# A change to a kernel

A Trainium2 kernel in Tile for eight cores. Each change is traced through the code before it is run; then its result is given, and at the end why.

## The inputs

From the reference program:

~~~python
kernel_name = 'mk_adaln_d1_jaxref_r8_2b9be3'
~~~

The reference program's inputs, by name, type and shape, before any split over the cores:

~~~text
L0_attn_x: bfloat16 [8, 512, 128]
L0_attn_Wq: bfloat16 [128, 128]
L0_attn_bq: bfloat16 [128]
L0_attn_Wk: bfloat16 [128, 128]
L0_attn_bk: bfloat16 [128]
L0_attn_Wv: bfloat16 [128, 128]
L0_attn_bv: bfloat16 [128]
L0_attn_Wp: bfloat16 [128, 128]
L0_attn_bp: bfloat16 [128]
L0_ffn_shared_gate: bfloat16 [256, 128]
L0_ffn_shared_up: bfloat16 [256, 128]
L0_ffn_shared_down: bfloat16 [128, 256]
L0_ffn_gate_w: bfloat16 [8, 128, 256]
L0_ffn_up_w: bfloat16 [8, 128, 256]
L0_ffn_down_w: bfloat16 [8, 256, 128]
L0_ffn_router_w: bfloat16 [8, 128]
L0_ffn_routing_bias: bfloat16 [8]
L0_c: bfloat16 [8, 128]
L0_wmod: bfloat16 [128, 768]
~~~

## The kernel

This version passes the check below.

~~~python
import numpy as np
import ml_dtypes
import concourse.bass as bass
import concourse.tile as tile
from concourse import mybir
BF = mybir.dt.bfloat16
FH = mybir.dt.float16
F32 = mybir.dt.float32
ALU = mybir.AluOpType
ACTF = mybir.ActivationFunctionType
ET = mybir.EngineType
AX = mybir.AxisListType
NH = 16
DH = 8
NE = 8
EPS = 1e-5
NC_ = 4
BANKS = {"S": 3, "y": 1, "m": 1, "P": 4, "sl": 4, "sk": 99}
def input_shard_spec():
    b = ("core_a", "core_b", "hbm")
    return {"L0_attn_x": (b, None, None), "L0_c": (b, None)}
def _consts():
    ident = np.eye(128, dtype=np.float32)
    hm = (np.arange(128)[:, None] // DH == np.arange(NH)[None, :]).astype(np.float32)
    iota = np.broadcast_to(np.arange(NE, dtype=np.float32)[None, :], (128, NE))
    b = np.concatenate([ident, hm, iota], axis=1).astype(ml_dtypes.bfloat16)
    return np.concatenate([ident.astype(np.float16).view(np.uint16), b.view(np.uint16)], axis=1).view(ml_dtypes.bfloat16)
LAT = {"T": 190.0, "A": 190.0, "V": 140.0, "G": 80.0, "D": 1800.0}
SAME = {"T": 0.0, "A": 120.0, "V": 130.0, "G": 60.0, "D": 0.0}
LOOK = {"V": 1200.0}
BOUND = 70.0
NWARM = 75
WSTEP = 107.0
XS = ("dma", "dma", "pe", "pe")
XE = ("V", "V", "V", "V")
HP_ = ("VGV", "VGV", "VVV", "VVV")
UM = ("VVV", "VVV", "AAA", "AAA")
SLACK = 60.0
class Buf:
    def __init__(self, tag, make):
        self.tag, self.make, self.users, self.t = tag, make, [], None
    def __getitem__(self, k):
        if self.t is None:
            self.t = self.make()
        return self.t[k]
class Plan:
    def __init__(self):
        self.ops = []
        self.lastw = {}
        self.readers = {}
    def op(self, e, dur, fn, r="", w="", p=0.0, bufs=(), at=0.0):
        o = dict(i=len(self.ops), w=w, e=e, dur=dur, fn=fn, p=p, bufs=list(bufs), at=at, deps=set())
        for n in r.split():
            assert n in self.lastw, n
            o["deps"].add(self.lastw[n])
            self.readers.setdefault(n, []).append(o["i"])
        for n in w.split():
            if n in self.lastw:
                o["deps"].add(self.lastw[n])
            o["deps"].update(x for x in self.readers.get(n, ()) if x != o["i"])
            self.lastw[n] = o["i"]
            self.readers[n] = []
        o["deps"].discard(o["i"])
        for b in o["bufs"]:
            b.users.append(o["i"])
        self.ops.append(o)
        return o
    def run(self, look=150.0):
        ops = self.ops
        n = len(ops)
        fin = [None] * n
        sta = [None] * n
        free = dict.fromkeys("TAVGD", 0.0)
        slots = {t: [0.0] * k for t, k in BANKS.items()}
        held = {}
        left = {}
        for o in ops:
            for b in o["bufs"]:
                left[id(b)] = len(b.users)
        todo = {e: [o for o in ops if o["e"] == e] for e in "TAVGD"}
        order = []
        def ready(o):
            t = o["at"]
            for d in o["deps"]:
                if fin[d] is None:
                    return None
                de = ops[d]["e"]
                t = max(t, fin[d] + (SAME[de] if de == o["e"] else LAT[de]))
            for b in o["bufs"]:
                if id(b) not in held:
                    if not slots[b.tag]:
                        return None
                    t = max(t, min(slots[b.tag]))
            return t
        while len(order) < n:
            best = None
            for e in "DTAVG":
                c = []
                for o in todo[e]:
                    t = ready(o)
                    if t is not None:
                        c.append((max(t, free[e]), o["p"], o["i"], o))
                if not c:
                    continue
                t0 = min(x[0] for x in c)
                c.sort(key=lambda z: (z[1], z[2]))
                x = next(z for z in c if z[0] <= t0 + look)
                if e in LOOK:
                    u = next((z for z in c if z[0] <= t0 + LOOK[e]), x)
                    if u[1] < -50000:
                        x = u
                for z in c:
                    if z[0] + (z[3]["dur"](z[0]) if callable(z[3]["dur"]) else z[3]["dur"]) <= x[0] + (SLACK if x[1] < -50000 else 0.0):
                        x = z
                        break
                if best is None or x[0] < best[0]:
                    best = x
            assert best is not None, "planner deadlock"
            t, _, _, o = best
            d = o["dur"](t) if callable(o["dur"]) else o["dur"]
            sta[o["i"]], fin[o["i"]] = t, t + d
            free[o["e"]] = t + d
            todo[o["e"]].remove(o)
            order.append(o)
            for b in o["bufs"]:
                if id(b) not in held:
                    s = min(slots[b.tag])
                    slots[b.tag].remove(s)
                    held[id(b)] = 0.0
                held[id(b)] = max(held[id(b)], t + d + LAT[o["e"]])
                left[id(b)] -= 1
                if left[id(b)] == 0:
                    slots[b.tag].append(held[id(b)])
        order.sort(key=lambda o: (sta[o["i"]], o["i"]))
        self.sta, self.fin = sta, fin
        return order
def mmc(n):
    return lambda t: n * (0.835 if t < 4930 else 0.425 if t < 8350 else 0.515)
def kernel(tc, ins, outs):
    nc = tc.nc
    out = outs[0]
    V, A, T, G, S = nc.vector, nc.scalar, nc.tensor, nc.gpsimd, nc.sync
    cst = nc.inline_tensor(_consts(), name="cst")
    pl = Plan()
    op = pl.op
    with (
        tc.sbuf_pool(name="w", bufs=1) as wp,
        tc.sbuf_pool(name="s", bufs=4) as sp,
        tc.sbuf_pool(name="pt", bufs=4) as pp,
        tc.tile_pool(name="dram", bufs=1, space=bass.MemoryType.DRAM) as dp,
        tc.psum_pool(name="ps", bufs=3) as ps,
        tc.psum_pool(name="ps1", bufs=1) as ps1,
    ):
        def sb(shape, dt, name):
            return wp.tile(shape, dt, name=name)
        x = sb([128, 4, 128], BF, "x")
        w4 = sb([128, 4, 128], BF, "w4")
        ct = sb([128, 1], BF, "ct")
        cs = sb([128, 280], BF, "cs")
        wmod = sb([128, 768], BF, "wmod")
        b4 = sb([128, 4], BF, "b4")
        bb = sb([128, 4], F32, "bb")
        rw = sb([8, 128], BF, "rw")
        rbb = sb([128, 8], BF, "rbb")
        gw = sb([128, 9, 256], BF, "gw")
        uw = sb([128, 9, 256], BF, "uw")
        dw = sb([128, 9, 2, 128], BF, "dw")
        sg = sb([128, 2, 128], BF, "sg")
        su = sb([128, 2, 128], BF, "su")
        sd = sb([128, 256], BF, "sd")
        mhalf = sb([128, 4], F32, "mhalf")
        eb = sb([128, 4], F32, "eb")
        onesh = sb([128, 128], FH, "onesh")
        vaug = sb([128, 4, NH, 9], FH, "vaug")
        identh = cs[:, 0:128].bitcast(FH)
        ident = cs[:, 128:256]
        hm = cs[:, 256:272]
        iota = cs[:, 272:280]
        every = [sb([128, 8, 128], BF, "every%d" % c) for c in range(NC_)]
        cc = []
        def ps_buf(tag, shape, dt, name):
            pool = ps if tag == "S" else ps1
            return Buf(tag, lambda: pool.tile(shape, dt, name=name, tag=tag))
        def load(eng, dst, src, name, at):
            op("D", 0.0, lambda: eng.dma_start(out=dst, in_=src), w=name, at=at, p=len(pl.ops))
        dmas = [
            (S, x[:], ins["L0_attn_x"][0].rearrange("(p j) c -> p j c", j=4), "x", 2230),
            (A, wmod[:], ins["L0_wmod"][:, :], "wmod", 3000),
            (S, ct[:], ins["L0_c"].rearrange("a k -> k a"), "ct", 3000),
            (A, cs[:], cst[:, :], "cs", 3350),
            (S, w4[:, 0], ins["L0_attn_Wq"][:, :], "wq", 3700),
            (S, w4[:, 1], ins["L0_attn_Wk"][:, :], "wk", 4050),
            (G, b4[:, 0:1], ins["L0_attn_bq"][:].unsqueeze(1), "bq", 3900),
            (G, b4[:, 1:2], ins["L0_attn_bk"][:].unsqueeze(1), "bk", 4050),
            (S, w4[:, 2], ins["L0_attn_Wv"][:, :], "wv", 4400),
            (S, w4[:, 3], ins["L0_attn_Wp"][:, :], "wp", 4800),
            (S, b4[:, 2:3], ins["L0_attn_bv"][:].unsqueeze(1), "bv", 5200),
            (S, b4[:, 3:4], ins["L0_attn_bp"][:].unsqueeze(1), "bp", 5600),
            (S, sg[:], ins["L0_ffn_shared_gate"].rearrange("(p i) h -> p i h", i=2), "sg", 6200),
            (S, su[:], ins["L0_ffn_shared_up"].rearrange("(p i) h -> p i h", i=2), "su", 6600),
            (S, sd[:], ins["L0_ffn_shared_down"][:, :], "sd", 7000),
            (S, rw[:], ins["L0_ffn_router_w"][:, :], "rw", 7400),
            (S, rbb[:], ins["L0_ffn_routing_bias"][:].partition_broadcast(128), "rbb", 7800),
            (S, gw[:, 0:8], ins["L0_ffn_gate_w"].rearrange("e h i -> h e i"), "gw", 9800),
            (S, uw[:, 0:8], ins["L0_ffn_up_w"].rearrange("e h i -> h e i"), "uw", 11400),
            (S, dw[:, 0:8], ins["L0_ffn_down_w"].rearrange("e (p i) h -> p e i h", i=2), "dw", 13000),
        ]
        for eng, dst, src, nm, at in dmas:
            eng.dma_start(out=dst, in_=src)
            op("D", 0.0, lambda: None, w=nm, at=at - 1800.0, p=-1e7)
        zz = sb([128, 128], BF, "zz")
        warm = ps_buf("y", [128, 128], F32, "warm")
        op("V", 40, lambda: V.memset(zz[:], 0.0), w="zz", at=300, p=-1e6)
        for i in range(NWARM):
            op("T", mmc(128), lambda: T.matmul(warm[:, 0:128], zz[:], zz[:], start=True, stop=True), r="zz", bufs=[warm], at=300 + WSTEP * i, p=1e9)
        P0 = -1000.0
        k_ = [P0]
        def nxt():
            k_[0] += 1
            return k_[0]
        e1 = sb([128, 1], F32, "e1")
        cT = sb([128, 2], BF, "cT")
        sw = sb([128, 4, 128], FH, "sw")
        al = sb([128, 4], F32, "al")
        wT = sb([128, 4, 128], FH, "wT")
        mod = sb([128, 6], F32, "mod")
        op("G", 31, lambda: G.memset(mhalf[:], -0.5), w="mhalf", at=2500, p=nxt())
        op("G", 31, lambda: G.memset(eb[:], float(np.exp(-1.0))), w="eb", at=2500, p=nxt())
        op("A", 94, lambda: A.activation(e1[:], ct[:], ACTF.Exp, scale=-1.0), r="ct", w="e1", p=nxt())
        st1 = sb([128, 4, 6], F32, "st1")
        mv1 = sb([128, 4, 2], F32, "mv1")
        rs1 = [sb([128, 2], F32, "rs1_%d" % g) for g in range(2)]
        for g in range(2):
            for j in (2 * g, 2 * g + 1):
                op("V", 202, lambda j=j: V.bn_stats(st1[:, j], x[:, j]), r="x", w="st1%d" % j, p=nxt())
            for j in (2 * g, 2 * g + 1):
                op("V", 75, lambda j=j: V.bn_aggr(mv1[:, j], st1[:, j]), r="st1%d" % j, w="mv1%d" % j, p=nxt())
            op("G", 175, lambda g=g: G.tensor_scalar(rs1[g][:], mv1[:, 2 * g : 2 * g + 2, 1], EPS, None, ALU.add), r="mv1%d mv1%d" % (2 * g, 2 * g + 1), w="rs1%d" % g, p=nxt())
            op("G", 664, lambda g=g: G.tensor_tensor(rs1[g][:], rs1[g][:], mhalf[:, 0:2], ALU.pow), r="mhalf", w="rs1%d" % g, p=nxt())
        op("V", 69, lambda: V.tensor_scalar(e1[:], e1[:], 1.0, None, ALU.add), w="e1", p=P0 - 10)
        op("V", 75, lambda: V.reciprocal(e1[:], e1[:]), w="e1", p=P0 - 9)
        op("V", 69, lambda: V.tensor_scalar(cT[:, 0:1], ct[:], e1[:], None, ALU.mult), r="ct e1", w="cT", p=P0 - 8)
        op("V", 69, lambda: V.scalar_tensor_tensor(cT[:, 1:2], ct[:], e1[:], cT[:, 0:1], ALU.mult, ALU.subtract), r="ct e1", w="cT", p=P0 - 7)
        for i, n_ in enumerate("qk"):
            op("A", 200, lambda i=i: A.activation(sw[:, i], w4[:, i], ACTF.Sign), r="w" + n_, w="sw" + n_, p=nxt())
        op("G", 125, lambda: G.tensor_copy(bb[:, 0:2], b4[:, 0:2]), r="bq bk", w="bbqk", p=nxt() + 1)
        op("V", 335, lambda: V.tensor_reduce(al[:, 0:2], w4[:, 0:2], AX.X, ALU.add, apply_absolute_value=True), r="wq wk", w="alqk", p=-900)
        op("V", 70, lambda: V.tensor_scalar(al[:, 0:2], al[:, 0:2], 1.0 / 128, None, ALU.mult), w="alqk", p=-900)
        wtp = ps_buf("S", [128, 4, 512], FH, "wtp")
        for i in range(2):
            op("T", mmc(128), lambda i=i: T.transpose(wtp[:, 0, i * 128 : (i + 1) * 128], sw[:, i], identh), r="sw%s cs" % "qk"[i], w="wtp%d" % i, bufs=[wtp], p=nxt())
        op("A", 264, lambda: A.copy(wT[:, 0:2].rearrange("p a b -> p (a b)"), wtp[:, 0, 0:256]), r="wtp0 wtp1", w="wTqk", bufs=[wtp], p=nxt())
        mps = ps_buf("S", [128, 2, 512], F32, "mps")
        def f_mps():
            for i in range(6):
                T.matmul(mps[:, 0, 2 * i : 2 * i + 2], wmod[:, i * 128 : (i + 1) * 128], cT[:], start=True, stop=True)
        op("T", 170, f_mps, r="cT wmod", w="mps", bufs=[mps], p=nxt())
        op("V", 77, lambda: V.tensor_reduce(mod[:], mps[:, 0, 0:12].rearrange("p (i z) -> p i z", z=2), AX.X, ALU.add), r="mps", w="mod", bufs=[mps], p=nxt())
        op("V", 70, lambda: V.tensor_scalar(mod[:, 1::3], mod[:, 1::3], 1.0, None, ALU.add), w="mod", p=nxt())
        op("A", 200, lambda: A.activation(sw[:, 2], w4[:, 2], ACTF.Sign), r="wv", w="swv", p=nxt())
        vtp = ps_buf("m", [128, 256], FH, "vtp")
        op("T", mmc(128), lambda: T.transpose(vtp[:, 0:128], sw[:, 2], identh), r="swv cs", w="vtp", bufs=[vtp], p=nxt())
        nm1 = sb([128, 1], F32, "nm1")
        op("V", 70, lambda: V.scalar_tensor_tensor(nm1[:], mv1[:, 3:4, 0], -1.0, rs1[1][:, 1:2], ALU.mult, ALU.mult), r="mv13 rs11", w="nm1", p=nxt())
        xn = [sb([128, 128], FH, "xn1_%d" % j) for j in range(4)]
        op("A", 387, lambda: A.activation(xn[3][:], x[:, 3], ACTF.Identity, scale=rs1[1][:, 1:2], bias=nm1[:]), r="x rs11 nm1", w="xn3", p=nxt())
        for j in range(3):
            op("V", 223, lambda j=j: V.tensor_scalar(xn[j][:], x[:, j], mv1[:, j, 0:1], rs1[j // 2][:, j % 2 : j % 2 + 1], ALU.subtract, ALU.mult),
               r="x mv1%d rs1%d" % (j, j // 2), w="xn%d" % j, p=nxt())
        op("A", 158, lambda: A.copy(wT[:, 2], vtp[:, 0:128]), r="vtp", w="wTv", bufs=[vtp], p=nxt() + 20)
        hTs = [sb([128, 256], FH, "hT%d" % i) for i in range(2)]
        tps = [ps_buf("S", [128, 2, 1024], FH, "tp1_%d" % i) for i in range(2)]
        def tpa(i):
            return tps[i][:, 0]
        for j in range(4):
            op("T", mmc(128), lambda j=j: T.transpose(tpa(j // 2)[:, (j % 2) * 128 : (j % 2) * 128 + 128], xn[j][:], identh),
               r="xn%d cs" % j, w="tp1%d" % j, bufs=[tps[j // 2]], p=nxt())
        op("V", 319, lambda: V.tensor_scalar(hTs[0][:], tpa(0)[:, 0:256], mod[:, 1:2], mod[:, 0:1], ALU.mult, ALU.add),
           r="tp10 tp11 mod", w="hT0", bufs=[tps[0]], p=nxt())
        op("A", 451, lambda: A.activation(hTs[1][:], tpa(1)[:, 0:256], ACTF.Identity, scale=mod[:, 1:2], bias=mod[:, 0:1]),
           r="tp12 tp13 mod", w="hT1", bufs=[tps[1]], p=nxt())
        q0 = sb([128, 128], FH, "q0")
        q1 = sb([128, 384], FH, "q1")
        ks = [sb([128, 256], FH, "k%d" % i) for i in range(2)]
        kp0 = ps_buf("S", [128, 2, 512], F32, "kp0")
        qp0 = ps_buf("S", [128, 2, 512], F32, "qp0")
        op("T", mmc(256), lambda: T.matmul(kp0[:, 0, 0:256], wT[:, 1], hTs[0][:], start=True, stop=True), r="wTqk hT0", w="kp0", bufs=[kp0], p=nxt())
        op("T", mmc(128), lambda: T.matmul(qp0[:, 0, 0:128], wT[:, 0], hTs[0][:, 0:128], start=True, stop=True), r="wTqk hT0", w="qp0", bufs=[qp0], p=nxt())
        op("A", 451, lambda: A.activation(ks[0][:], kp0[:, 0, 0:256], ACTF.Identity, scale=al[:, 1:2], bias=bb[:, 1:2]), r="kp0 alqk bbqk", w="k0", bufs=[kp0], p=nxt())
        op("V", 319, lambda: V.tensor_scalar(q0[:], qp0[:, 0, 0:128], al[:, 0:1], bb[:, 0:1], ALU.mult, ALU.add), r="qp0 alqk bbqk", w="q0", bufs=[qp0], p=nxt())
        kp1 = ps_buf("S", [128, 2, 512], F32, "kp1")
        qp1 = ps_buf("m", [128, 512], F32, "qp1")
        op("T", mmc(256), lambda: T.matmul(kp1[:, 0, 0:256], wT[:, 1], hTs[1][:], start=True, stop=True), r="wTqk hT1", w="kp1", bufs=[kp1], p=nxt())
        op("A", 451, lambda: A.activation(ks[1][:], kp1[:, 0, 0:256], ACTF.Identity, scale=al[:, 1:2], bias=bb[:, 1:2]), r="kp1 alqk bbqk", w="k1", bufs=[kp1], p=nxt())
        op("G", 283, lambda: G.memset(vaug[:, :, :, 8:9], 1.0), w="va0 va1", at=3000, p=nxt())
        op("G", 135, lambda: G.memset(onesh[:], 1.0), w="onesh", at=3000, p=nxt())
        vps = ps_buf("m", [128, 512], F32, "vps")
        def f_v(i):
            for s in (2 * i, 2 * i + 1):
                T.matmul(vps[:, s * 128 : (s + 1) * 128], hTs[s // 2][:, (s % 2) * 128 : (s % 2) * 128 + 128], wT[:, 2], start=True, stop=True)
        for i in range(2):
            op("T", mmc(256), lambda i=i: f_v(i), r="wTv hT%d" % i, w="vps%d" % i, bufs=[vps], p=500 + i)
        for i in range(2):
            op("V", 331, lambda i=i: V.tensor_copy(vaug[:, 2 * i : 2 * i + 2, :, 0:8], vps[:, i * 256 : (i + 1) * 256].rearrange("p (s h d) -> p s h d", s=2, h=NH)),
               r="vps0 vps1", w="va%d" % i, bufs=[vps], p=500 + i)
        def f_q1():
            T.matmul(qp1[:, 0:128], wT[:, 0], hTs[0][:, 128:256], start=True, stop=True)
            T.matmul(qp1[:, 128:384], wT[:, 0], hTs[1][:], start=True, stop=True)
        op("T", mmc(384), f_q1, r="wTqk hT0 hT1", w="qp1", bufs=[qp1], p=-100)
        op("V", 590, lambda: V.tensor_scalar(q1[:], qp1[:, 0:384], al[:, 0:1], bb[:, 0:1], ALU.mult, ALU.add), r="qp1 alqk bbqk", w="q1a q1b", bufs=[qp1], p=-440 + 45)
        qma = sb([128, NH, 128], FH, "qma")
        qmb = sb([128, NH, 384], FH, "qmb")
        for h in range(NH):
            op("V", 163, lambda h=h: V.tensor_scalar(qma[:, h], q0[:], hm[:, h : h + 1], None, ALU.mult), r="q0 cs", w="qa%d" % h, p=-450 + 10 * h if h < 4 else 10 * h)
        op("G", 2900, lambda: G.memset(qmb[:].bitcast(F32), 0.0), w=" ".join("qb%d" % h for h in range(NH)), at=2900, p=-600)
        for h in range(NH):
            op("D", 600, lambda h=h: S.dma_start(out=qmb[DH * h : DH * h + DH, h], in_=q1[DH * h : DH * h + DH, :]), r="q1a q1b", w="qb%d" % h, p=5000 + 10 * h)
        q2 = sb([128, 512], BF, "q2")
        k2 = sb([128, 512], BF, "k2")
        mx = sb([16, 2], F32, "mx")
        vb = sb([16, 1], F32, "vb")
        vbh = sb([16, 1], BF, "vbh")
        ones16 = sb([16, 128], BF, "ones16")
        unsafe = sb([128, 1], mybir.dt.int32, "unsafe")
        yfb = sb([128, 4, 128], FH, "yfb")
        FP = 6000.0
        op("G", 30, lambda: G.memset(ones16[:], 1.0), w="ones16", at=5000, p=FP)
        op("G", 240, lambda: G.memset(yfb[:].bitcast(F32), 0.0), w="yfb", at=5000, p=FP + 5)
        op("G", 380, lambda: G.tensor_tensor(q2[:, 0:128], q0[:], q0[:], ALU.mult), r="q0", w="q2a", p=FP)
        op("G", 1000, lambda: G.tensor_tensor(q2[:, 128:512], q1[:], q1[:], ALU.mult), r="q1a q1b", w="q2b", p=FP + 1)
        for i in range(2):
            op("G", 650, lambda i=i: G.tensor_tensor(k2[:, i * 256 : i * 256 + 256], ks[i][:], ks[i][:], ALU.mult), r="k%d" % i, w="k2%d" % i, p=FP)
        for i, (src, rr) in enumerate(((q2, "q2a q2b"), (k2, "k20 k21"))):
            nb = ps_buf("m", [128, 512], F32, "nb%d" % i)
            op("T", lambda t: 220 + mmc(512)(t), lambda src=src, nb=nb: T.matmul(nb[0:16, :], hm, src[:], start=True, stop=True), r="cs " + rr, w="nb%d" % i, bufs=[nb], p=FP)
            op("V", 602, lambda nb=nb, i=i: V.reduce_max(mx[:, i : i + 1], nb[0:16, :], AX.X), r="nb%d" % i, w="mx%d" % i, bufs=[nb], p=FP)
        op("V", 70, lambda: V.tensor_tensor(vb[:], mx[:, 0:1], mx[:, 1:2], ALU.mult), r="mx0 mx1", w="vb", p=FP)
        op("V", 70, lambda: V.tensor_scalar(vb[:], vb[:], 1.0 / (DH * BOUND * BOUND), None, ALU.mult), w="vb", p=FP)
        op("V", 70, lambda: V.tensor_tensor(vb[:], vb[:], vb[:], ALU.mult), w="vb", p=FP)
        op("V", 70, lambda: V.tensor_tensor(vbh[:], vb[:], vb[:], ALU.mult), r="vb", w="vbh", p=FP)
        nf = ps_buf("m", [128, 512], F32, "nf")
        op("T", 250, lambda: T.matmul(nf[:, 0:1], ones16[:], vbh[:], start=True, stop=True), r="ones16 vbh", w="nf", bufs=[nf], p=FP)
        ok = sb([128, 1], F32, "ok")
        op("V", 70, lambda: V.tensor_scalar(ok[:], nf[:, 0:1], 1.0, None, ALU.is_lt), r="nf", w="ok", bufs=[nf], p=FP)
        op("V", 70, lambda: V.tensor_scalar(unsafe[:], ok[:], -1.0, 1.0, ALU.mult, ALU.add), r="ok", w="unsafe", p=FP)
        def f_guard():
            rv = nc.values_load(unsafe[0:1, 0:1], min_val=0, max_val=1)
            with tc.If(rv > 0):
                for j in range(4):
                    with tc.For_i(0, NH) as h:
                        qh = sb([128, 128], FH, "fb_q%d" % j)
                        dd = sb([128, 512], F32, "fb_d%d" % j)
                        pt = sb([128, 512], FH, "fb_p%d" % j)
                        mr = sb([128, 2], F32, "fb_m%d" % j)
                        V.tensor_scalar(qh[:], q0[:] if j == 0 else q1[:, j * 128 - 128 : j * 128], hm[:, bass.ds(h, 1)], None, ALU.mult)
                        sp_ = ps1.tile([128, 512], F32, name="fb_s%d" % j, tag="m")
                        for i in range(2):
                            T.matmul(sp_[:, i * 256 : i * 256 + 256], qh[:], ks[i][:], start=True, stop=True)
                        V.reduce_max(mr[:, 0:1], sp_[:], AX.X)
                        V.tensor_scalar(dd[:], sp_[:], mr[:, 0:1], -(DH ** -0.5), ALU.subtract, ALU.mult)
                        G.tensor_tensor(dd[:], eb[:, 0:1].to_broadcast([128, 512]), dd[:], ALU.pow)
                        V.reduce_sum(mr[:, 1:2], dd[:], AX.X)
                        V.reciprocal(mr[:, 1:2], mr[:, 1:2])
                        V.tensor_scalar(pt[:], dd[:], mr[:, 1:2], None, ALU.mult)
                        tp_ = ps1.tile([128, 4, 256], FH, name="fb_t%d" % j, tag="m")
                        for i in range(4):
                            T.transpose(tp_[:, i, 0:128], pt[:, i * 128 : i * 128 + 128], identh)
                        p2 = sb([128, 4, 128], FH, "fb_pt%d" % j)
                        V.tensor_copy(p2[:], tp_[:, :, 0:128])
                        yp_ = ps1.tile([128, 512], F32, name="fb_y%d" % j, tag="m")
                        for i in range(4):
                            T.matmul(yp_[:, 0:8], p2[:, i], vaug[:, i, bass.ds(h, 1), 0:8].rearrange("p a d -> p (a d)"), start=(i == 0), stop=(i == 3))
                        V.tensor_copy(yfb[:, j, bass.ds(h * DH, DH)], yp_[:, 0:8])
        op("T", 500, lambda: None, r="unsafe", w="gT", p=FP)
        op("A", 100, lambda: None, r="unsafe", w="gA", p=FP)
        op("G", 500, lambda: None, r="unsafe", w="gG", p=FP)
        op("V", 500, f_guard, r="unsafe eb cs q0 q1a q1b k0 k1 va0 va1 gT gA gG", w="yfb", p=FP)
        LP = 1000.0
        gabp = sb([128, 2], F32, "gabp")
        dga = sb([128, 128], FH, "dga")
        dgb = sb([128, 128], FH, "dgb")
        s2 = sb([128, 2], F32, "s2")
        apg = sb([128, 1], F32, "apg")
        wpg = sb([128, 128], FH, "wpg")
        gbB = sb([128, 128], F32, "gbB")
        rwT = sb([128, 8], BF, "rwT")
        gg = mod[:, 2::3]
        op("V", 70, lambda: V.tensor_scalar(s2[:], gg, 0.0, 2.0, ALU.is_ge, ALU.mult), r="mod", w="s2", p=LP)
        gf = sb([128, 2], F32, "gf")
        op("V", 70, lambda: V.scalar_tensor_tensor(gf[:], gg, -1.0, gg, ALU.mult, ALU.max), r="mod", w="gf", p=LP)
        op("V", 70, lambda: V.tensor_scalar(gf[:], gf[:], 0.25, None, ALU.max), w="gf", p=LP)
        op("V", 70, lambda: V.scalar_tensor_tensor(gf[:], s2[:], -1.0, gf[:], ALU.add, ALU.mult), r="s2", w="gf", p=LP)
        op("V", 70, lambda: V.tensor_copy(bb[:, 2:4], b4[:, 2:4]), r="bv bp", w="bbvp", p=LP)
        op("V", 335, lambda: V.tensor_reduce(al[:, 2:4], w4[:, 2:4], AX.X, ALU.add, apply_absolute_value=True), r="wv wp", w="alvp", p=LP)
        op("V", 70, lambda: V.tensor_scalar(al[:, 2:4], al[:, 2:4], 1.0 / 128, None, ALU.mult), w="alvp", p=LP)
        op("V", 70, lambda: V.tensor_tensor(apg[:], al[:, 3:4], gf[:, 0:1], ALU.mult), r="alvp gf", w="apg", p=LP)
        op("A", 200, lambda: A.activation(sw[:, 3], w4[:, 3], ACTF.Sign), r="wp", w="swp", p=-600)
        op("V", 163, lambda: V.tensor_scalar(wpg[:], sw[:, 3], apg[:], None, ALU.mult), r="swp apg", w="wpg", p=LP)
        op("V", 70, lambda: V.tensor_tensor(gabp[:, 0:1], gf[:, 0:1], bb[:, 3:4], ALU.mult), r="gf bbvp", w="gabp0", p=LP)
        op("V", 70, lambda: V.tensor_copy(gabp[:, 1:2], gf[:, 1:2]), r="gf", w="gabp1", p=LP - 1)
        op("V", 163, lambda: V.tensor_scalar(dgb[:], identh, gabp[:, 1:2], None, ALU.mult), r="gabp1 cs", w="dgb", p=LP - 1)
        op("V", 163, lambda: V.tensor_scalar(dga[:], identh, gabp[:, 0:1], None, ALU.mult), r="gabp0 cs", w="dga", p=LP)
        t2 = ps_buf("m", [128, 128], F32, "t2")
        op("T", mmc(128), lambda: T.matmul(t2[:, 0:128], onesh[:], dgb[:], start=True, stop=True), r="onesh dgb", w="t2", bufs=[t2], p=LP - 1)
        op("V", 198, lambda: V.tensor_copy(gbB[:], t2[:, 0:128]), r="t2", w="gbB", bufs=[t2], p=LP)
        t3 = ps_buf("m", [128, 1024], BF, "t3")
        def f_t3(i):
            T.transpose(t3[:, i * 128 : (i + 1) * 128], sg[:, i], ident)
            T.transpose(t3[:, 256 + i * 128 : 256 + (i + 1) * 128], su[:, i], ident)
            T.transpose(t3[:, 512 + i * 128 : 512 + (i + 1) * 128], sd[:, i::2], ident)
            if i == 1:
                T.transpose(t3[:, 768:776], rw[:], ident[0:8, 0:8])
        for i in range(2):
            op("T", mmc(384 + 100 * i), lambda i=i: f_t3(i), r="sg su sd rw cs", w="t3", bufs=[t3], p=LP + 1)
        op("V", 198, lambda: V.tensor_copy(dw[:, 8].rearrange("p i h -> p (i h)"), t3[:, 512:768]), r="t3", w="dw8", bufs=[t3], p=LP + 2)
        op("V", 198, lambda: V.tensor_copy(gw[:, 8], t3[:, 0:256]), r="t3", w="gw8", bufs=[t3], p=LP + 3)
        op("V", 198, lambda: V.tensor_copy(uw[:, 8], t3[:, 256:512]), r="t3", w="uw8", bufs=[t3], p=LP + 3)
        op("V", 70, lambda: V.tensor_copy(rwT[:], t3[:, 768:776]), r="t3", w="rwT", bufs=[t3], p=LP + 3)
        t1 = ps_buf("m", [128, 256], FH, "t1")
        op("T", mmc(128), lambda: T.transpose(t1[:, 0:128], wpg[:], identh), r="wpg cs", w="t1", bufs=[t1], p=LP + 4)
        op("V", 192, lambda: V.tensor_scalar(wT[:, 3], t1[:, 0:128], al[:, 2:3], None, ALU.mult), r="t1 alvp", w="wTp", bufs=[t1], p=LP + 4)
        op("V", 192, lambda: V.scalar_tensor_tensor(dga[:], t1[:, 0:128], bb[:, 2:3], dga[:], ALU.mult, ALU.add), r="t1 bbvp", w="dga", bufs=[t1], p=LP + 4)
        for e in (8, 0, 1, 2, 3, 4, 5, 6, 7):
            op("G", 625, lambda e=e: G.tensor_tensor(dw[:, e], dw[:, e], gbB[:].unsqueeze(1).to_broadcast([128, 2, 128]), ALU.mult),
               r="gbB dw" if e < 8 else "gbB", w="dw8" if e == 8 else "dw_%d" % e, p=20000 + e)
        scale = DH ** -0.5
        HP = 4
        def attention(c, base):
            yb = ps_buf("y", [128, NH, 9], F32, "y%d" % c)
            for hg in range(NH // HP):
                for s2 in range(2):
                    t = hg * 2 + s2
                    p = base + 1000 * t
                    Sb = ps_buf("S", [128, 2, 512], F32, "S%d_%d" % (c, t))
                    Pb = Buf("P", lambda c=c: pp.tile([128, 2, HP, 128], BF, name="P"))
                    def f_s(Sb=Sb, hg=hg, s2=s2):
                        q_ = (qma if c == 0 else qmb)[:, HP * hg : HP * hg + HP]
                        if c:
                            q_ = q_[:, :, (c - 1) * 128 : c * 128]
                        for b in range(2):
                            T.matmul(Sb[:, b].rearrange("p (h t) -> p h t", h=HP), ks[s2][:, b * 128 : b * 128 + 128], q_, start=True, stop=True)
                    def f_e(Sb=Sb, Pb=Pb):
                        A.activation(Pb[:].rearrange("p a b c -> p (a b c)"), Sb[:].rearrange("p a b -> p (a b)"), ACTF.Exp, scale=scale)
                    def f_av(Pb=Pb, hg=hg, s2=s2):
                        for b in range(2):
                            for i in range(HP):
                                T.matmul(
                                    yb[:, HP * hg + i],
                                    Pb[:, b, i],
                                    vaug[:, 2 * s2 + b, HP * hg + i],
                                    start=(hg == 0 and s2 == 0 and b == 0 and i == 0),
                                    stop=(hg == NH // HP - 1 and s2 == 1 and b == 1 and i == HP - 1),
                                    skip_group_check=True,
                                )
                    qs_ = " ".join("q%s%d" % ("a" if c == 0 else "b", HP * hg + i) for i in range(HP))
                    tk = "%d_%d" % (c, t)
                    op("T", mmc(1024), f_s, r="k%d %s" % (s2, qs_), w="S" + tk, bufs=[Sb], p=p)
                    op("A", 904, f_e, r="S" + tk, w="P" + tk, bufs=[Sb, Pb], p=p)
                    op("T", 205, f_av, r="P%s va%d" % (tk, s2), w="y%d" % c, bufs=[Pb, yb], p=p + 500)
            return yb
        def post(c, yb, p):
            ys = sb([128, NH], F32, "ysum%d" % c)
            yn = sb([128, 128], FH, "yn%d" % c)
            C = str(c)
            mt = "y" if c == NC_ - 1 else "m"
            op("V", 170, lambda: V.reciprocal(ys[:], yb[:, :, 8]), r="y" + C, w="ys" + C, bufs=[yb], p=p)
            op("V", 202, lambda: V.tensor_tensor(yn[:].rearrange("p (h d) -> p h d", h=NH), yb[:, :, 0:8], ys[:].unsqueeze(2).to_broadcast([128, NH, 8]), ALU.mult),
               r="ys%s y%s" % (C, C), w="yn" + C, bufs=[yb], p=p)
            op("V", 190, lambda: V.copy_predicated(yn[:], unsafe[:].to_broadcast([128, 128]), yfb[:, c]), r="unsafe yfb", w="yn" + C, p=p)
            ytp = ps_buf(mt, [128, 256], FH, "ytp" + C)
            yT = sb([128, 128], FH, "yT" + C)
            op("T", mmc(128), lambda: T.transpose(ytp[:, 0:128], yn[:], identh), r="yn%s cs" % C, w="ytp" + C, bufs=[ytp], p=p)
            op("V", 131, lambda: V.tensor_copy(yT[:], ytp[:, 0:128]), r="ytp" + C, w="yT" + C, bufs=[ytp], p=p)
            pps = ps_buf(mt, [128, 128], F32, "pps" + C)
            def f_p():
                T.matmul(pps[:, 0:128], ident, x[:, c], start=True, stop=False)
                T.matmul(pps[:, 0:128], onesh[:], dga[:], start=False, stop=False)
                T.matmul(pps[:, 0:128], yT[:], wT[:, 3], start=False, stop=True)
            op("T", mmc(384), f_p, r="yT%s x onesh dga wTp cs" % C, w="pps" + C, bufs=[pps], p=p)
            xc = sb([128, 128], F32, "xc_" + C)
            st = sb([128, 6], F32, "st2" + C)
            mv = sb([128, 2], F32, "mv2" + C)
            rs = sb([128, 1], F32, "rs2" + C)
            op("V", 198, lambda: V.bn_stats(st[:], pps[:, 0:128]), r="pps" + C, w="st" + C, bufs=[pps], p=p)
            op("V", 75, lambda: V.bn_aggr(mv[:], st[:]), r="st" + C, w="mv" + C, p=p)
            op("V", 70, lambda: V.tensor_scalar(rs[:], mv[:, 1:2], EPS, None, ALU.add), r="mv" + C, w="rs" + C, p=p)
            op("G", 505, lambda: G.tensor_tensor(rs[:], rs[:], mhalf[:, 0:1], ALU.pow), r="mhalf", w="rs" + C, p=p)
            x2 = sb([128, 128], FH, "x2_" + C)
            op("V", 192, lambda: V.tensor_scalar(xc[:], pps[:, 0:128], mv[:, 0:1], None, ALU.subtract), r="pps%s mv%s" % (C, C), w="xc" + C, bufs=[pps], p=p)
            op("V", 130, lambda: V.tensor_scalar(x2[:], xc[:], rs[:], None, ALU.mult), r="xc%s rs%s" % (C, C), w="x2" + C, p=p)
            tp = ps_buf(mt, [128, 256], FH, "tp2" + C)
            h2 = sb([128, 128], FH, "h2T" + C)
            op("T", mmc(128), lambda: T.transpose(tp[:, 0:128], x2[:], identh), r="x2%s cs" % C, w="tp" + C, bufs=[tp], p=p)
            op("V", 252, lambda: V.tensor_scalar(h2[:], tp[:, 0:128], mod[:, 4:5], mod[:, 3:4], ALU.mult, ALU.add), r="tp%s mod" % C, w="h2" + C, bufs=[tp], p=p)
            lps = ps_buf(mt, [128, 128], F32, "lps" + C)
            op("T", 30, lambda: T.matmul(lps[:, 0:8], h2[:], rwT[:], start=True, stop=True), r="h2%s rwT" % C, w="lps" + C, bufs=[lps], p=p)
            lg = sb([128, 8], F32, "lg" + C)
            m8 = sb([128, 8], F32, "m8" + C)
            i8 = sb([128, 8], mybir.dt.uint32, "i8" + C)
            i2 = sb([128, 2], F32, "i2" + C)
            ex = sb([128, 2], F32, "ex" + C)
            sm = sb([128, 1], F32, "sm" + C)
            mn = sb([128, 1], F32, "mn" + C)
            w0 = sb([128, 8], FH, "w0" + C)
            w1 = sb([128, 8], FH, "w1" + C)
            op("V", 77, lambda: V.tensor_tensor(lg[:], lps[:, 0:8], rbb[:], ALU.add), r="lps%s rbb" % C, w="lg" + C, bufs=[lps], p=p)
            op("V", 77, lambda: V.max(m8[:], lg[:]), r="lg" + C, w="m8" + C, p=p)
            op("G", 670, lambda: G.tensor_tensor(ex[:], eb[:, 0:2], m8[:, 0:2], ALU.pow), r="eb m8" + C, w="ex" + C, p=p)
            op("V", 77, lambda: V.max_index(i8[:], m8[:], lg[:]), r="m8%s lg%s" % (C, C), w="i8" + C, p=p + 1)
            op("V", 70, lambda: V.tensor_copy(i2[:], i8[:, 0:2]), r="i8" + C, w="i2" + C, p=p + 1)
            op("V", 131, lambda: V.tensor_scalar(w1[:], iota, i2[:, 1:2], None, ALU.is_equal), r="cs i2" + C, w="w1" + C, p=p + 1)
            op("V", 138, lambda: V.scalar_tensor_tensor(w0[:], iota, i2[:, 0:1], w1[:], ALU.is_equal, ALU.subtract), r="cs i2%s w1%s" % (C, C), w="w0" + C, p=p + 1)
            op("V", 75, lambda: V.scalar_tensor_tensor(sm[:], ex[:, 0:1], 2.0, ex[:, 1:2], ALU.add, ALU.add), r="ex" + C, w="sm" + C, p=p)
            op("V", 75, lambda: V.reciprocal(sm[:], sm[:]), w="sm" + C, p=p)
            op("V", 75, lambda: V.scalar_tensor_tensor(mn[:], ex[:, 1:2], 1.0, sm[:], ALU.add, ALU.mult), r="ex%s sm%s" % (C, C), w="mn" + C, p=p)
            op("V", 138, lambda: V.scalar_tensor_tensor(w0[:], w0[:], mn[:], w1[:], ALU.mult, ALU.add), r="mn%s w1%s" % (C, C), w="w0" + C, p=p)
            xs = sb([128, 8, 128], BF, "xs" + C)
            if XS[c] == "pe":
                bps = ps_buf("S", [128, 8, 128], F32, "bps" + C)
                def f_b(g):
                    for i in range(4):
                        e = g * 4 + i
                        T.matmul(bps[:, e], w0[:, e : e + 1].to_broadcast([128, 128]), identh, start=True, stop=True)
                for g in range(2):
                    op("T", mmc(512), lambda g=g: f_b(g), r="cs w0" + C, w="bps%s%d" % (C, g), bufs=[bps], p=p)
                for g in range(2):
                    op("V", 602, lambda g=g: V.tensor_tensor(xs[:, 4 * g : 4 * g + 4], bps[:, 4 * g : 4 * g + 4], h2[:].unsqueeze(1).to_broadcast([128, 4, 128]), ALU.mult),
                       r="bps%s%d h2%s" % (C, g, C), w="xs%s%d" % (C, g), bufs=[bps], p=p + g)
            else:
                wtb = ps_buf(mt, [128, 256], FH, "wtb" + C)
                wt = sb([8, 128], BF, "wt" + C)
                wB = sb([128, 8, 128], BF, "wB" + C)
                wd = dp.tile([8, 128], BF, name="wd" + C)
                op("T", 60, lambda: T.transpose(wtb[0:8, 0:128], w0[:], identh), r="cs w0" + C, w="wtb" + C, bufs=[wtb], p=p)
                op("V", 131, lambda: V.tensor_copy(wt[:], wtb[0:8, 0:128]), r="wtb" + C, w="wt" + C, bufs=[wtb], p=p)
                op("D", 600, lambda: S.dma_start(out=wd[:, :], in_=wt[:]), r="wt" + C, w="wd" + C, p=0)
                op("D", 1400, lambda: S.dma_start(out=wB[:], in_=wd[:, :].partition_broadcast(128)), r="wd" + C, w="wB" + C, p=0)
                for g in range(2):
                    if XE[c] == "V":
                        op("V", 335, lambda g=g: V.tensor_tensor(xs[:, 4 * g : 4 * g + 4], wB[:, 4 * g : 4 * g + 4], h2[:].unsqueeze(1).to_broadcast([128, 4, 128]), ALU.mult),
                           r="wB%s h2%s" % (C, C), w="xs%s%d" % (C, g), p=p + 3000 + g)
                    else:
                        ts = ["xs%s%d_%d" % (C, g, k) for k in range(2)]
                        for k in range(2):
                            e = 4 * g + 2 * k
                            op("G", 640, lambda e=e: G.tensor_tensor(xs[:, e : e + 2], wB[:, e : e + 2], h2[:].unsqueeze(1).to_broadcast([128, 2, 128]), ALU.mult),
                               r="wB%s h2%s" % (C, C), w=ts[k], p=p + 3000 + g)
                        op("D", 0, lambda: None, r=" ".join(ts), w="xs%s%d" % (C, g), at=-9e9, p=-1e9)
            return (xc, mv), h2, xs
        def ffn(c, x1, h2, xs, p):
            C = str(c)
            last = c == NC_ - 1
            groups = ((8,), (0, 1, 2, 3), (4, 5, 6, 7))
            hd = sb([128, 9, 2, 128], BF, "hd" + C)
            us = sb([128, 9, 2, 128], BF, "us" + C)
            fin = "P%d_7" % (NC_ - 1)
            o = 0
            hdt = []
            for u, es in enumerate(groups):
                m = len(es)
                w = m * 256
                pu = p + 20 * u
                tk = "%s%d" % (C, u)
                def f_mm(dst, wt, rhs, es=es):
                    for a, e in enumerate(es):
                        for i in range(2):
                            T.matmul(dst()[:, a, i], wt[:, 8, i * 128 : (i + 1) * 128] if e == 8 else wt[:, e, i::2], rhs(e), start=True, stop=True)
                def buf(nm, m=m, tk=tk):
                    return ps_buf("S", [128, 4, 2, 128], F32, nm + "p" + tk)
                def flat(a, m=m):
                    return a[:, 0:m].rearrange("p a i t -> p (a i t)")
                hsl = lambda t, o=o, m=m: t[:, o : o + m].rearrange("p a i t -> p (a i t)")
                o += m
                xr = "" if es[0] == 8 else "xs%s%d" % (C, u - 1)
                ub = buf("U")
                um = UM[c][u]
                op("T", mmc(w), lambda ub=ub, f_mm=f_mm: f_mm(lambda: ub[:], uw, lambda e: h2[:] if e == 8 else xs[:, e]),
                   r="h2%s uw uw8 %s%s" % (C, xr, " useq" if um == "V" else " " + fin), w="U" + tk, bufs=[ub], p=pu + (PU if um == "V" else 0))
                if um == "V":
                    op("V", 68 + 1.042 * w, lambda ub=ub, flat=flat, hsl=hsl: V.tensor_copy(hsl(us), flat(ub[:])), r="U" + tk, w="us%s useq" % tk, bufs=[ub], p=pu + PU)
                elif um == "A":
                    op("A", 52 + 0.833 * w, lambda ub=ub, flat=flat, hsl=hsl: A.copy(hsl(us), flat(ub[:])), r="U" + tk, w="us" + tk, bufs=[ub], p=pu + 1e6 + 10)
                gb = buf("G")
                if c < 2:
                    slt = sb([128, w], BF, "sl" + tk)
                    slb = Buf("sk", lambda slt=slt: slt)
                else:
                    slb = Buf("sl", lambda: sp.tile([128, 1024], BF, name="sl"))
                op("T", mmc(w), lambda gb=gb, f_mm=f_mm: f_mm(lambda: gb[:], gw, lambda e: h2[:]),
                   r="h2%s gw gw8 S%d_7" % (C, NC_ - 1), w="G" + tk, bufs=[gb], p=pu + 1e5)
                op("A", 52 + 0.833 * w, lambda gb=gb, w=w, slb=slb, flat=flat: A.activation(slb[:, 0:w], flat(gb[:]), ACTF.Silu),
                   r="G%s %s tl" % (tk, fin), w="sl" + tk, bufs=[gb, slb], p=pu + 1e6)
                pool = HP_[c][u] == "G"
                if pool:
                    hts = ["hd%s_%d" % (tk, e) for e in range(m)]
                else:
                    hts = ["hd" + tk]
                hdt.append(" ".join(hts))
                for e in range(m) if pool else ():
                    op("G", 640, lambda e=e, slb=slb, o=o, m=m: G.tensor_tensor(
                        hd[:, o - m + e].rearrange("p i t -> p (i t)"), us[:, o - m + e].rearrange("p i t -> p (i t)"), slb[:, e * 256 : e * 256 + 256], ALU.mult),
                       r="us%s sl%s" % (tk, tk), w="hd%s_%d" % (tk, e), bufs=[slb], p=pu)
                if not pool:
                    if um == "X":
                        op("V", 68 + 1.042 * w, lambda w=w, slb=slb, hsl=hsl, ub=ub, flat=flat: V.tensor_tensor(hsl(hd), flat(ub[:]), slb[:, 0:w], ALU.mult),
                           r="U%s sl%s" % (tk, tk), w="hd" + tk, bufs=[slb, ub], p=pu)
                    else:
                        op("V", 68 + 0.521 * w, lambda w=w, slb=slb, hsl=hsl: V.tensor_tensor(hsl(hd), hsl(us), slb[:, 0:w], ALU.mult),
                           r="us%s sl%s" % (tk, tk), w="hd" + tk, bufs=[slb], p=pu)
            acc = ps_buf("m", [128, 512], F32, "acc" + C)
            def f_d(u, es):
                q = 0 if u == 0 else 1 if u == 1 else 5
                for a, e in enumerate(es):
                    for i in range(2):
                        T.matmul(acc[:, 0:128], hd[:, q + a, i], dw[:, e, i], start=(e == 8 and i == 0), stop=(e == 7 and i == 1), skip_group_check=True)
            for u, es in enumerate(groups):
                dr = " ".join("dw8" if e == 8 else "dw_%d" % e for e in es)
                allhd = hdt[u] if last else " ".join(hdt)
                op("T", mmc(len(es) * 256), lambda u=u, es=es: f_d(u, es), r="%s %s" % (allhd, dr), w="acc" + C, bufs=[acc], p=p + 200)
            ob = sb([128, 128], BF, "ob" + C)
            op("V", 205, lambda: V.scalar_tensor_tensor(ob[:], acc[:, 0:128], x1[1][:, 0:1], x1[0][:], ALU.add, ALU.add), r="acc%s xc%s mv%s" % (C, C, C), w="ob" + C, bufs=[acc], p=p)
            def f_out():
                inc = cc[0].remote_dma_broadcast_einops(every[c][:], ob[:], remote_sem=cc[0].sems[c], repeat="R p f -> S p R f")
                cc[0].wait_inc(cc[0].sems[c], inc, acquire=[every[c][:]])
                S.dma_start(out=out.rearrange("b (p j) c -> p b j c", j=4)[:, :, c], in_=every[c][:])
            op("G", 300, f_out, r="ob" + C, w="out" + C, p=p)
        PU = 0.0
        op("D", 0, lambda: None, w="useq")
        PRI = {"att": lambda c: 8000.0 * c + 1000, "post": lambda c: -90000.0 + 100 * c, "ffn": lambda c: 500.0 + 8000 * c}
        ybs = [attention(c, PRI["att"](c)) for c in range(NC_)]
        op("A", 1283, lambda: None, r="P%d_7" % (NC_ - 1), w="tl", p=-1e6)
        for c in range(NC_):
            f = post(c, ybs[c], PRI["post"](c))
            ffn(c, *f, PRI["ffn"](c))
        seq = pl.run()
        with tc.collective(replica_groups=[list(range(8))], shared_outs=[t[:] for t in every], sems=NC_) as ccx:
            cc.append(ccx)
            with tc.manual_schedule(engines={ET.Activation, ET.DVE, ET.Pool, ET.PE}):
                for o in seq:
                    o["fn"]()
~~~

## The check

Each version is built for the chip and then run in the instruction-level simulator with its race detector on. The run must end, and the outputs must be finite and agree with the reference within bounds. A version can fail by a data race, a semaphore race, a deadlock, NaN or inf, wrong values, a read of memory that it has not written, or a refusal by the build. The simulator fills memory that was never written with NaN and refuses most reads of bytes that still belong to an earlier tile. Tile gives a tile its slot at its first write; tiles of one tag take their slots in the order in which the code first writes them, while other ready work may be reordered; a deadlock over slots is found when the kernel is built.

## Change 1, to the kernel above

~~~diff
--- before.py
+++ after.py
@@ -33,8 +33,8 @@
 WSTEP = 107.0
 XS = ("dma", "dma", "pe", "pe")
 XE = ("V", "V", "V", "V")
-HP_ = ("VGV", "VGV", "VVV", "VVV")
-UM = ("VVV", "VVV", "AAA", "AAA")
+HP_ = ('VGV', 'VGV', 'VVV', 'VVV')
+UM = ('VVV', 'VVV', 'AAX', 'AAX')
 SLACK = 60.0
 class Buf:
     def __init__(self, tag, make):
@@ -323,14 +323,14 @@
         ones16 = sb([16, 128], BF, "ones16")
         unsafe = sb([128, 1], mybir.dt.int32, "unsafe")
         yfb = sb([128, 4, 128], FH, "yfb")
-        FP = 6000.0
+        FP = 900.0
         op("G", 30, lambda: G.memset(ones16[:], 1.0), w="ones16", at=5000, p=FP)
         op("G", 240, lambda: G.memset(yfb[:].bitcast(F32), 0.0), w="yfb", at=5000, p=FP + 5)
         op("G", 380, lambda: G.tensor_tensor(q2[:, 0:128], q0[:], q0[:], ALU.mult), r="q0", w="q2a", p=FP)
-        op("G", 1000, lambda: G.tensor_tensor(q2[:, 128:512], q1[:], q1[:], ALU.mult), r="q1a q1b", w="q2b", p=FP + 1)
+        op("V", 268, lambda: V.tensor_tensor(q2[:, 128:512], q1[:], q1[:], ALU.mult), r="q1a q1b", w="q2b", p=FP + 1)
         for i in range(2):
             op("G", 650, lambda i=i: G.tensor_tensor(k2[:, i * 256 : i * 256 + 256], ks[i][:], ks[i][:], ALU.mult), r="k%d" % i, w="k2%d" % i, p=FP)
-        for i, (src, rr) in enumerate(((q2, "q2a q2b"), (k2, "k20 k21"))):
+        for i, (src, rr) in enumerate(((k2, "k20 k21"), (q2, "q2a q2b"))):
             nb = ps_buf("m", [128, 512], F32, "nb%d" % i)
             op("T", lambda t: 220 + mmc(512)(t), lambda src=src, nb=nb: T.matmul(nb[0:16, :], hm, src[:], start=True, stop=True), r="cs " + rr, w="nb%d" % i, bufs=[nb], p=FP)
             op("V", 602, lambda nb=nb, i=i: V.reduce_max(mx[:, i : i + 1], nb[0:16, :], AX.X), r="nb%d" % i, w="mx%d" % i, bufs=[nb], p=FP)
@@ -626,7 +626,7 @@
             op("G", 300, f_out, r="ob" + C, w="out" + C, p=p)
         PU = 0.0
         op("D", 0, lambda: None, w="useq")
-        PRI = {"att": lambda c: 8000.0 * c + 1000, "post": lambda c: -90000.0 + 100 * c, "ffn": lambda c: 500.0 + 8000 * c}
+        PRI = {"att": lambda c: 8000.0 * c + 1000, "post": lambda c: -90000.0 + 100 * c - (1000 if c == 3 else 0), "ffn": lambda c: 500.0 + 8000 * c}
         ybs = [attention(c, PRI["att"](c)) for c in range(NC_)]
         op("A", 1283, lambda: None, r="P%d_7" % (NC_ - 1), w="tl", p=-1e6)
         for c in range(NC_):
~~~

### Trace

1. Hunks:
- `UM`: group 2 of chunks 2 and 3 goes from "A" to "X", dropping its `us` copy; `hd` then reads `ub` (PSUM, tag "S") directly. `HP_` changes quotes only.
- `FP` 6000 to 900: priority of the norm bound, `nb0`, `nb1`, `nf` (tag "m", one slot) and the guard. `q2b` moves from G to V. The `nb` loop order is swapped.
- `PRI["post"]` is 1000 lower for c=3.

2. UM "X": is `us` read unwritten? For u=2 both UM copies are skipped, and the hd branch takes `V.tensor_tensor(hsl(hd), flat(ub[:]), slb[:, 0:w], ALU.mult)`. No `us` slice 5..8 is read, and pool is false because HP_ is "VVV". The operands are one PSUM fp32 and one SBUF bf16 tensor. The Trainium skill allows VectorE at most one PSUM tensor input, which holds. Width is 4×256 = 1024 fp32, two banks, both inside the `[128,4,2,128]` tile.

3. Can "X" exhaust tag "S" (3 slots)? U holds its slot until hd; only c=2 and c=3 can do this, two slots in all. The third serves G, which the Silu frees without waiting for its own group's hd. `Plan.run` lists the users of ub (T, V) and frees the slot after the last. This closes.

4. `q2b` on V: bf16 output from fp16 `q1`, shape [128,384], names unchanged; 128+384 = 512 columns are written before the matmul. The nb swap puts k2 in `mx[:,0]` and q2 in `mx[:,1]`; their product is symmetric. Closes.

5. `post` for c=3 is only a priority; its "y" tiles depend on `P3_7` through `y3`. Dependencies still govern them.

6. FP: the guard contains `ps1.tile(..., tag="m")` three times per loop, but its plan entry `op("V", 500, f_guard, ...)` lists no bufs. Question: can another "m" tile be live, written by T and with V reads still to come, where the guard is emitted? `BANKS` gives "m" one slot. The other late "m" tiles are `t2` (p 999), `t3` (1001) and `t1` (1004). With FP=6000 these ranked ahead of the guard chain; with 900 they rank behind it.

7. Who holds "m" around then, with approximate planner times? `qp1` is read by the V op at p -395. `vps` (500) follows, but its V copies rank behind `qa4..qa15` (40..150, 12×163 = 1956), so they end near 10.8 µs. G has finished k2 by about 9.9, so `nb0` (900) takes the slot before t3 (1001). `q2b` runs on V just after the va copies, so `nb1` follows nb0 directly. No t tile fits between them.

8. Between nb1 and nf lie four vb ops of 70 with gaps of 130. One t tile can enter here: t2 if dgb is ready. Its 198 copy does not fit a 130 gap, so it waits for the chain, then nf takes the slot. At most one of the three t tiles appears to be served here, leaving two or more after nf.

9. After nf: `ok` ends at time 0 and m is free at +140. `unsafe` ends at +200, so gT (500 on T) is ready at +340. If T is idle at +140, gT is 200 away, outside `look=150`, so the first t3 transpose is taken (198, ending +338). gT then runs +340 to +840; the second t3 op follows. Its V reads are ready only near +1290, while the guard is ready at +1030 (gT end plus 190), unless A delays gA or G delays gG.

10. If T is busy with an S matmul at +140 instead, gT runs first, and T then takes t3 as it ends. That is 190 before the guard can start; t3 is again written before the guard and read after it. If t3 went earlier and t2 is next, t1 meets the same window. A late gG could let the short t1 reads pass, so the exact position depends on planner times estimated here.

11. Consequence: `manual_schedule` keeps the engine order. The guard's `sp_` needs the single "m" slot, held by t3 until `V.tensor_copy(dw[:, 8]...)`, which stands behind the guard on V. V waits in the guard for T's matmul, and that matmul waits for a slot only later V work frees. This is a cycle even if the If is never taken, because slots are assigned when the kernel is built.

12. Weighing: operands, names and "S" slots close. The one open fault is the guard's unplanned use of "m", now ranked before t2/t3/t1. The estimate places a t tile across it, though planner timing could still miss. Forecast: the build reports a deadlock over the "m" slot.

Verdict before the run: it deadlocks (chance of passing: 36 in 100).

### Result

The version deadlocked.

~~~text
concourse.bass_interp.DeadlockException: Deadlock detected!
Tile fb_s0_663 (needed by I-645, BassTileConditionalBlock from kernel.py::348) is waiting for a slot of tag 'm' of pool 'ps1' (bufs=1); all of that tag's slots are held by t3_622.
If the tiles on a line above must be live at the same time, raise bufs= for their tag or give some of them another tag.
Core 0, ins I-802, InstMatmult from kernel.py::447 deadlocked waiting for instruction I-645, BassTileConditionalBlock from kernel.py::348 to start in instruction I-802
Core 0, ins I-803, InstMatmult from kernel.py::447 deadlocked waiting for instruction I-802, InstMatmult from kernel.py::447 to start in instruction I-803
Core 0, ins I-804, InstMatmult from kernel.py::447 deadlocked waiting for instruction I-803, InstMatmult from kernel.py::447 to start in instruction I-804
Core 0, ins I-806, InstMatmult from kernel.py::447 deadlocked waiting for instruction I-802, InstMatmult from concourse/kerne
~~~

## Trying a fix

Steps 6 to 11 found it: `fb_s0_663`, wanted by block I-645, is `sp_` of the guard, and `t3_622` holds the one "m" slot. The guard's plan entry must claim that slot, so the earlier `FP` can stay.

~~~diff
--- before.py
+++ after.py
@@ -375,5 +375,5 @@
         op("A", 100, lambda: None, r="unsafe", w="gA", p=FP)
         op("G", 500, lambda: None, r="unsafe", w="gG", p=FP)
-        op("V", 500, f_guard, r="unsafe eb cs q0 q1a q1b k0 k1 va0 va1 gT gA gG", w="yfb", p=FP)
+        op("V", 500, f_guard, r="unsafe eb cs q0 q1a q1b k0 k1 va0 va1 gT gA gG", w="yfb", bufs=[Buf("m", None)], p=FP)
         LP = 1000.0
         gabp = sb([128, 2], F32, "gabp")
~~~

The planner now starts the guard only after the last user of the previous "m" tile, and starts the next one only after the guard. No `t1`, `t2` or `t3` depends on the guard, so no planner cycle arises there. The `Buf` is never indexed, so it allocates nothing and the bank count stays at 8. The moved guard reshuffles later "S" and "sl" use; two U tiles held under "X" are the remaining risk, which looks small. Chance of passing: 85 in 100.

The patched version passed the check.

The run confirms that `bufs=[Buf("m", None)]` on the guard's entry ends the deadlock with `FP = 900.0` and every other line of the change kept; the patched version was not run on a chip. It cures the fault: the planner places the guard only where "m" is free. It gives up planning other "m" tiles across the guard. The run does not show where the guard now stands or that "S" has slots to spare.

## Why change 1 failed

The rule that decides the case: a one-slot tag passes to its next tile only after the last access to the tile before, read or write, and `manual_schedule` keeps the written order, so a block that needs the slot must not stand ahead of that access on its engine. The rule comes from the code and the message.

With `FP = 6000.0`, `t2`, `t3` and `t1` ranked ahead of the guard. Its tiles were just as unplanned then, and only that order kept these three off them.

On a chip. The build stops while the instructions are being ordered, so no program exists and nothing reaches a chip.

The trace in hindsight. Step 6 decided it, with steps 9 to 11 placing `t3` across the guard; the message confirms that holder. Step 11 is imprecise twice: "held by t3 until `V.tensor_copy(dw[:, 8]...)`" is false, since four V ops read `t3` (`dw8`, `gw8`, `uw8`, `rwT`) and the slot waits for the last; "V waits in the guard for T's matmul" is false, since the whole conditional block waits for the slot before it starts. Step 6's list of the other late "m" tiles is incomplete, since `post` for chunks 0 to 2 and every `acc` use that tag too; they follow the guard through `yfb`, so they cannot lie across it. Steps 7 to 10 rested on estimated planner times; the first result settles the doubt in step 10 and the hedge in step 12, but not which of the two paths was taken. The patched version passed with only the slot added to the guard's plan entry, which bears out step 6's point about the missing bufs.

To carry over. When a priority is changed in a hand planner, check every op which allocates, inside its function, a pool tile whose tag other ops share. Either it claims that tag's slot in its `bufs`, or dependencies must keep the tag's other tiles off it; otherwise an unlisted tile in a one-slot tag is safe only by the old order.
